# A change to a kernel

A Trainium2 kernel in raw Bass. Each change is traced through the code before it is run; then its result is given, and at the end why.

## The reference

~~~python
import numpy as np
import jax
import jax.numpy as jnp
def _softmax(x, axis=-1):
    return jax.nn.softmax(x, axis=axis)
def _gelu(x):
    return jax.nn.gelu(x, approximate=True)
def _silu(x):
    return jax.nn.silu(x)
def _sigmoid(x):
    return jax.nn.sigmoid(x)
def _layernorm(x, axis=-1, eps=1e-05):
    m = jnp.mean(x, axis=axis, keepdims=True)
    v = jnp.var(x, axis=axis, keepdims=True)
    return (x - m) / jnp.sqrt(v + eps)
def _scatter_add(tgt, idx, src, axis=0):
    return tgt.at[idx].add(src)
def _segment_sum(src, seg, n):
    return jax.ops.segment_sum(src, seg, n)
kernel_name = 'mk_rec_standalone_d1_rec_r8_cd14e1'
def setup_inputs(seed: int=0):
    np.random.seed(seed)
    _w = jnp.asarray
    def _rec_inputs():
        import jax
        import jax.numpy as jnp
        _rk = jax.random.key(seed)
        r_F = -7.10856e-05 + 0.999911 * jax.random.normal(jax.random.fold_in(_rk, 1), (2048, 64, 128), jnp.float32)
        return r_F
    r_F = _rec_inputs()
    def _L0_rec_setup():
        import jax, jax.numpy as jnp
        import numpy as np
        B, NF, D = (1024, 64, 128)
        key = jax.random.key(seed)
        k1, k2, k3, k4 = jax.random.split(key, 4)
        F = jax.random.normal(k1, (B, NF, D), dtype=jnp.float32)
        W = jax.random.normal(k2, (NF, NF, D), dtype=jnp.float32) * 0.05
        K_w = jax.random.normal(k3, (D, D), dtype=jnp.float32) * (1.0 / np.sqrt(D))
        Q_w = jax.random.normal(k4, (D, D), dtype=jnp.float32) * (1.0 / np.sqrt(D))
        return {'F': F, 'W': W, 'K_w': K_w, 'Q_w': Q_w}
    _L0_rec_all = _L0_rec_setup()
    _L0_rec_in = {k: v for k, v in _L0_rec_all.items() if k in ('W', 'K_w', 'Q_w')}
    del _L0_rec_all
    return {'r_F': r_F, 'L0_rec_W': _L0_rec_in['W'], 'L0_rec_K_w': _L0_rec_in['K_w'], 'L0_rec_Q_w': _L0_rec_in['Q_w']}
def reference(r_F, L0_rec_W, L0_rec_K_w, L0_rec_Q_w):
    import jax
    import jax.numpy as jnp
    def _L0_rec_ref(F, W, K_w, Q_w):
        import jax, jax.numpy as jnp
        import numpy as np
        B, NF, D = (1024, 64, 128)
        Kf = jnp.einsum('bjd,ed->bje', F, K_w)
        S = jnp.einsum('bid,bjd->bij', F, Kf)
        out = jnp.einsum('bij,ijd->bid', S, W)
        out = out + jnp.einsum('bid,ed->bie', F, Q_w)
        return out
    y = _L0_rec_ref(r_F, L0_rec_W, L0_rec_K_w, L0_rec_Q_w)
    return y
_drawn_inputs = setup_inputs
def setup_inputs(seed=0):
    import zlib
    import numpy as np
    out = dict(_drawn_inputs(seed))
    spreads = {}
    factors = {}
    for name, (base, spread) in spreads.items():
        noise = np.random.default_rng([zlib.crc32(name.encode()), seed]).standard_normal(out[name].shape)
        drawn = base * np.exp(spread * noise) if base else spread * noise
        out[name] = jnp.asarray(drawn.astype(out[name].dtype))
    for name, factor in factors.items():
        out[name] = (out[name] * factor).astype(out[name].dtype)
    return out
~~~

## The kernel

This version passes the check below.

~~~python
from contextlib import ExitStack
import concourse.bass as bass
from concourse import mybir
F32 = mybir.dt.float32
F32R = mybir.dt.float32r
ALU = mybir.AluOpType
COPY = mybir.ActivationFunctionType.Copy
P = 128
D = 128
N = 64
B = 2048
TILES = B // P
UNITS = 8
UB = P // UNITS
TOK = UB * N
KP = UB // 2
HALF = N // 2
IR = HALF // UNITS
BANK = 512
CK = BANK // (2 * N)
CHUNKS = UNITS * TOK // BANK
FIRST = 4
PIECES = FIRST * TOK // BANK
PAIRS = UNITS // 2
RING = 6
SPLIT = 3
OBUF = 5
WARM = 8
FILL = {2: 50}
FILL.update((t, 108) for t in range(3, TILES))
BOTH = [v for v in range(FIRST, TILES * UNITS) if v in (4, 5) or v >= UNITS and v % UNITS in (0, 4, 6)]
def build(nc, f_0, f_t, k_t, q_t, w, out):
    with ExitStack() as ctx:
        def sbuf(name, shape, dt=F32):
            return ctx.enter_context(nc.sbuf_tensor(name, shape, dt))
        def psum(name, shape):
            return ctx.enter_context(nc.psum_tensor(name, shape, F32))
        def sem(name):
            return ctx.enter_context(nc.semaphore(name))
        f_ring = sbuf("f_ring", [D, RING, 2, KP, 2, N])
        f_hi = sbuf("f_hi", [D, SPLIT, TOK], F32R)
        f_lo = sbuf("f_lo", [D, SPLIT, TOK], F32R)
        kf = sbuf("kf", [D, UNITS, KP, 2, N])
        s_t = sbuf("s_t", [P, HALF, P])
        w_sb = sbuf("w_sb", [P, HALF, D])
        q_out = sbuf("q_out", [D, 2, N, P])
        o_sb = sbuf("o_sb", [D, OBUF, 2, IR * P])
        k_raw, q_raw = s_t[:, 0, :], s_t[:, 1, :]
        k_hi = sbuf("k_hi", [D, D], F32R)
        k_lo = sbuf("k_lo", [D, D], F32R)
        q_hi = sbuf("q_hi", [D, D], F32R)
        q_lo = sbuf("q_lo", [D, D], F32R)
        zeros = f_hi[:, 2, 0:BANK]
        ps = psum("ps", [P, 8, BANK])
        f_half = [sem(f"f_half{n}") for n in range(4)]
        f_first = [sem(f"f_first{n}") for n in range(PIECES)]
        f_in = [sem(f"f_in{n}") for n in range(RING)]
        k_in, q_in, w_in = sem("k_in"), sem("q_in"), sem("w_in")
        o_stored = [sem(f"o_stored{n}") for n in range(OBUF)]
        zeros_done = sem("zeros_done")
        khi_done, klo_done = sem("khi_done"), sem("klo_done")
        qhi_done, qlo_done = sem("qhi_done"), sem("qlo_done")
        fhi_first, fhi_dve, flo_first = sem("fhi_first"), sem("fhi_dve"), sem("flo_first")
        fhi_done, flo_done = sem("fhi_done"), sem("flo_done")
        k_done, kf_copied = sem("k_done"), sem("kf_copied")
        q_done, q_copied = sem("q_done"), sem("q_copied")
        s_done, s_copied, s_copied_act = sem("s_done"), sem("s_copied"), sem("s_copied_act")
        o_done, out_done, out_half = sem("o_done"), sem("out_done"), sem("out_half")
        def wait(eng, semaphore, count):
            if count > 0:
                eng.wait_ge(semaphore, count)
        def f_cols(c):
            return f_ring[:, c // 4, c // 2 % 2, c % 2 * CK:(c % 2 + 1) * CK, :, :].rearrange("d k h i -> d (k h i)")
        def f_half_cols(h):
            return f_ring[:, 0, 0, h * (CK // 2):(h + 1) * (CK // 2), :, :].rearrange("d k h i -> d (k h i)")
        def half_cols(h):
            return slice(h * (BANK // 2), (h + 1) * (BANK // 2))
        def piece_cols(c):
            return slice(c % 2 * BANK, (c % 2 + 1) * BANK)
        def f_unit(v):
            return f_ring[:, v // 2 % RING, v % 2, :, :, :].rearrange("d k h i -> d (k h i)")
        def f_loads(v):
            return v // 2 // RING + (1 if v // 2 % RING >= 2 else 0)
        def scores_of(p):
            return ps[:, 2 * p:2 * p + 2, :].rearrange("p e (k s m) -> p s m (e k)", k=KP, s=2)
        def same_cols(p):
            return slice(2 * p * KP, 2 * (p + 1) * KP)
        def cross_cols(p):
            return slice(N + 2 * p * KP, N + 2 * (p + 1) * KP)
        def scores_of_unit(e):
            return ps[:, e, :].rearrange("p (k s m) -> p s m k", k=KP, s=2)
        def same_unit(e):
            return slice(e * KP, (e + 1) * KP)
        def cross_unit(e):
            return slice(N + e * KP, N + (e + 1) * KP)
        lower, upper = slice(0, N), slice(N, P)
        block = ctx.enter_context(nc.Block())
        @block.sync
        def _(sp):
            def load_half(h):
                sp.dma_start(f_half_cols(h), f_0[h // 2, :, half_cols(h % 2)]).then_inc(f_half[h], 16)
            def load_first(c):
                sp.dma_start(f_cols(c), f_0[c, :, :]).then_inc(f_first[c], 16)
            def load_f(p):
                sp.dma_start(f_ring[:, p % RING, :, :, :, :].rearrange("d u k h i -> d (u k h i)"),
                             f_t[p, :, :]).then_inc(f_in[p % RING], 16)
            def load_next(t, j):
                p = t * PAIRS + j + RING
                if p < TILES * PAIRS:
                    if j == 0:
                        sp.wait_ge(s_done, t * UNITS + 7)
                    else:
                        sp.wait_ge(s_done, t * UNITS + 2 * j + 2)
                        sp.wait_ge(k_done, (t + 1) * CHUNKS + 4 * j - 2)
                    load_f(p)
            def store(t, k):
                n = t * UNITS + k
                sp.wait_ge(out_done, n + 1)
                sp.dma_start(out[t, k, :, :],
                             o_sb[:, n % OBUF, :, :].rearrange("d s n -> d (s n)")).then_inc(o_stored[n % OBUF], 16)
            load_half(0)
            load_half(2)
            load_half(3)
            for c in range(2, PIECES):
                load_first(c)
            for p in range(2, RING):
                load_f(p)
            sp.dma_start(w_sb[:, :, :].rearrange("j m d -> j (m d)"), w).then_inc(w_in, 16)
            for t in range(TILES):
                if t >= 1:
                    for k in range(4, UNITS):
                        store(t - 1, k)
                for j in range(PAIRS):
                    load_next(t, j)
                if t < TILES - 1:
                    for k in range(4):
                        store(t, k)
            t = TILES - 1
            slot = t * UNITS % OBUF
            sp.wait_ge(out_half, 1)
            sp.dma_start(out[t, 0, :, 0:IR * P], o_sb[:, slot, 0, :]).then_inc(o_stored[slot], 16)
            sp.wait_ge(out_done, t * UNITS + 1)
            sp.dma_start(out[t, 0, :, IR * P:2 * IR * P], o_sb[:, slot, 1, :]).then_inc(o_stored[slot], 16)
            for k in range(1, UNITS):
                store(t, k)
            for n in range(OBUF):
                uses = len(range(n, TILES * UNITS, OBUF)) + (1 if n == slot else 0)
                sp.wait_ge(o_stored[n], 16 * uses)
        @block.scalar
        def _(act):
            def split_half(h):
                act.wait_ge(f_half[h], 16)
                nc.scalar.activation(f_hi[:, 0, half_cols(h)], f_half_cols(h), COPY).then_inc(fhi_first, 1)
            def split_first(c):
                act.wait_ge(f_first[c], 16)
                wait(act, q_done, 2 * (c // 2 - SPLIT) + 2)
                nc.scalar.activation(f_hi[:, c // 2 % SPLIT, piece_cols(c)], f_cols(c), COPY).then_inc(fhi_first, 1)
            def split_f(v):
                if v >= TILES * UNITS:
                    return
                act.wait_ge(f_in[v // 2 % RING], 16 * f_loads(v))
                act.wait_ge(q_done, 2 * (v - SPLIT) + 2)
                nc.scalar.activation(f_hi[:, v % SPLIT, :], f_unit(v), COPY).then_inc(fhi_done, 1)
            def copy_kf(t, c):
                act.wait_ge(k_done, t * CHUNKS + c + 1)
                nc.scalar.activation(kf[:, c // 2, c % 2 * CK:(c % 2 + 1) * CK, :, :].rearrange("d k h i -> d (k h i)"),
                                     ps[:, 2 * c % 8, :], COPY).then_inc(kf_copied, 1)
            def copy_q(t, c):
                act.wait_ge(q_done, t * CHUNKS + c + 1)
                if c == 0:
                    wait(act, out_done, (t - 1) * UNITS)
                at = c * CK
                nc.scalar.activation(
                    q_out[:, t % 2, :, :].rearrange("d i (h b) -> d i h b", h=2)[:, :, :, at:at + CK],
                    ps[:, (2 * c + 1) % 8, :].rearrange("d (k h i) -> d i h k", k=CK, h=2),
                    COPY).then_inc(q_copied, 1)
            def copy_s(t, p):
                act.wait_ge(s_done, t * UNITS + 2 * p + 2)
                src, same, cross = scores_of(p), same_cols(p), cross_cols(p)
                nc.scalar.activation(s_t[:, :, same], src[:, 0, :, :], COPY)
                nc.scalar.activation(s_t[upper, :, cross], src[lower, 1, :, :], COPY)
                nc.scalar.activation(s_t[lower, :, cross], src[upper, 1, :, :], COPY).then_inc(s_copied_act, 1)
            act.dma_start(k_raw, k_t).then_inc(k_in, 16)
            act.dma_start(f_half_cols(1), f_0[0, :, half_cols(1)]).then_inc(f_half[1], 16)
            act.dma_start(q_raw, q_t).then_inc(q_in, 16)
            act.wait_ge(k_in, 16)
            nc.scalar.activation(k_hi[:, :], k_raw, COPY).then_inc(khi_done, 1)
            split_half(0)
            split_half(1)
            act.wait_ge(q_in, 16)
            nc.scalar.activation(q_hi[:, :], q_raw, COPY).then_inc(qhi_done, 1)
            split_half(2)
            split_half(3)
            copy_kf(0, 0)
            copy_q(0, 0)
            split_first(3)
            copy_kf(0, 1)
            copy_q(0, 1)
            copy_kf(0, 2)
            split_first(5)
            copy_q(0, 2)
            copy_kf(0, 3)
            copy_q(0, 3)
            split_first(7)
            for c in range(4, CHUNKS):
                copy_kf(0, c)
                copy_q(0, c)
                if c == 7:
                    split_f(6)
                if c == 9:
                    split_f(7)
                if c == 13:
                    split_f(9)
            split_f(10)
            for t in range(1, TILES):
                copy_s(t - 1, 1)
                copy_s(t - 1, 3)
                for c in range(CHUNKS):
                    copy_kf(t, c)
                    copy_q(t, c)
                    if c % 4 == 1:
                        split_f(t * UNITS + 3 + c // 2)
                split_f((t + 1) * UNITS + 2)
            t, e = TILES - 1, UNITS - 1
            copy_s(t, 1)
            copy_s(t, 2)
            act.wait_ge(s_done, t * UNITS + e + 1)
            src, same, cross = scores_of_unit(e), same_unit(e), cross_unit(e)
            nc.scalar.activation(s_t[:, :, same], src[:, 0, :, :], COPY)
            nc.scalar.activation(s_t[upper, :, cross], src[lower, 1, :, :], COPY)
            nc.scalar.activation(s_t[lower, :, cross], src[upper, 1, :, :], COPY).then_inc(s_copied_act, 1)
        @block.vector
        def _(dve):
            def low_half(h):
                dve.wait_ge(fhi_first, h + 1)
                nc.vector.tensor_tensor(f_lo[:, 0, half_cols(h)], f_half_cols(h), f_hi[:, 0, half_cols(h)].bitcast(F32),
                                        ALU.subtract).then_inc(flo_first, 1)
            def low_piece(c):
                slot, cols = c // 2 % SPLIT, piece_cols(c)
                nc.vector.tensor_tensor(f_lo[:, slot, cols], f_cols(c), f_hi[:, slot, cols].bitcast(F32),
                                        ALU.subtract).then_inc(flo_first, 1)
            def low_first(c):
                dve.wait_ge(fhi_first, (c + 7) // 2)
                low_piece(c)
            def both_first(c):
                dve.wait_ge(f_first[c], 16)
                wait(dve, q_done, 2 * (c // 2 - SPLIT) + 2)
                if c == 4:
                    dve.wait_ge(k_done, 1)
                nc.vector.tensor_copy(f_hi[:, c // 2 % SPLIT, piece_cols(c)], f_cols(c)).then_inc(fhi_dve, 1)
                dve.wait_ge(fhi_dve, c // 2)
                low_piece(c)
            def low_unit(v):
                nc.vector.tensor_tensor(f_lo[:, v % SPLIT, :], f_unit(v), f_hi[:, v % SPLIT, :].bitcast(F32),
                                        ALU.subtract).then_inc(flo_done, 1)
            def low_f(v):
                if v >= TILES * UNITS:
                    return
                dve.wait_ge(fhi_done, sum(1 for x in range(FIRST, v + 1) if x not in BOTH))
                low_unit(v)
            def both_f(v):
                if v >= TILES * UNITS:
                    return
                dve.wait_ge(f_in[v // 2 % RING], 16 * f_loads(v))
                dve.wait_ge(q_done, 2 * (v - SPLIT) + 2)
                nc.vector.tensor_copy(f_hi[:, v % SPLIT, :], f_unit(v)).then_inc(fhi_dve, 1)
                dve.wait_ge(fhi_dve, 3 + sum(1 for x in BOTH if x <= v))
                low_unit(v)
            def copy_s(t, p):
                dve.wait_ge(s_done, t * UNITS + 2 * p + 2)
                src, same, cross = scores_of(p), same_cols(p), cross_cols(p)
                nc.vector.tensor_copy(s_t[:, :, same], src[:, 0, :, :])
                nc.vector.tensor_copy(s_t[upper, :, cross], src[lower, 1, :, :])
                nc.vector.tensor_copy(s_t[lower, :, cross], src[upper, 1, :, :]).then_inc(s_copied, 1)
            def sum_out(t, k):
                n = t * UNITS + k
                dve.wait_ge(o_done, n + 1)
                if k == 0:
                    dve.wait_ge(q_copied, (t + 1) * CHUNKS)
                again = 1 if n - OBUF == (TILES - 1) * UNITS else 0
                wait(dve, o_stored[n % OBUF], (n // OBUF + again) * 16)
                bank = 2 * k % 8
                nc.vector.tensor_tensor(
                    o_sb[:, n % OBUF, :, :], ps[:, bank:bank + 2, :],
                    q_out[:, t % 2, :, :].rearrange("d (s m) b -> d s (m b)", s=2)[:, :, k * IR * P:(k + 1) * IR * P],
                    ALU.add).then_inc(out_done, 1)
            def half_sum(k, half):
                t, bank = TILES - 1, 2 * k % 8
                n = t * UNITS + k
                return nc.vector.tensor_tensor(
                    o_sb[:, n % OBUF, half, :], ps[:, bank + half, :],
                    q_out[:, t % 2, half * HALF + k * IR:half * HALF + (k + 1) * IR, :].rearrange("d m b -> d (m b)"),
                    ALU.add)
            nc.vector.memset(zeros.bitcast(F32), 0.0).then_inc(zeros_done, 1)
            dve.wait_ge(khi_done, 1)
            nc.vector.tensor_tensor(k_lo[:, :], k_raw, k_hi[:, :].bitcast(F32),
                                    ALU.subtract).then_inc(klo_done, 1)
            low_half(0)
            low_half(1)
            dve.wait_ge(qhi_done, 1)
            nc.vector.tensor_tensor(q_lo[:, :], q_raw, q_hi[:, :].bitcast(F32),
                                    ALU.subtract).then_inc(qlo_done, 1)
            low_half(2)
            low_half(3)
            for c in range(2, PIECES, 2):
                both_first(c)
                low_first(c + 1)
            both_f(4)
            both_f(5)
            low_f(6)
            low_f(7)
            both_f(8)
            low_f(9)
            for t in range(TILES - 1):
                v = (t + 1) * UNITS
                copy_s(t, 0)
                low_f(v + 2)
                copy_s(t, 2)
                low_f(v + 3)
                both_f(v + 4)
                low_f(v + 5)
                both_f(v + 6)
                low_f(v + 7)
                both_f(v + 8)
                low_f(v + 9)
                for k in range(UNITS):
                    sum_out(t, k)
            t = TILES - 1
            copy_s(t, 0)
            e = UNITS - 2
            dve.wait_ge(s_done, t * UNITS + e + 1)
            src, same, cross = scores_of_unit(e), same_unit(e), cross_unit(e)
            nc.vector.tensor_copy(s_t[:, :, same], src[:, 0, :, :])
            nc.vector.tensor_copy(s_t[upper, :, cross], src[lower, 1, :, :])
            nc.vector.tensor_copy(s_t[lower, :, cross], src[upper, 1, :, :]).then_inc(s_copied, 1)
            n = t * UNITS
            dve.wait_ge(o_done, n + 1)
            dve.wait_ge(q_copied, TILES * CHUNKS)
            dve.wait_ge(o_stored[n % OBUF], n // OBUF * 16)
            half_sum(0, 0).then_inc(out_half, 1)
            half_sum(0, 1).then_inc(out_done, 1)
            for k in range(1, UNITS):
                sum_out(t, k)
        @block.tensor
        def _(pe):
            def three(dst, w_hi, w_lo, hi, lo):
                nc.tensor.matmul(dst, w_hi[:, :], hi, start=True, stop=False)
                nc.tensor.matmul(dst, w_hi[:, :], lo, start=False, stop=False)
                return nc.tensor.matmul(dst, w_lo[:, :], hi, start=False, stop=True)
            def k_product(c):
                three(ps[:, 2 * c % 8, :], k_hi, k_lo, f_hi[:, c // 2 % SPLIT, piece_cols(c)],
                      f_lo[:, c // 2 % SPLIT, piece_cols(c)]).then_inc(k_done, 1)
            def q_product(c):
                three(ps[:, (2 * c + 1) % 8, :], q_hi, q_lo, f_hi[:, c // 2 % SPLIT, piece_cols(c)],
                      f_lo[:, c // 2 % SPLIT, piece_cols(c)]).then_inc(q_done, 1)
            def k_halves(c):
                for h in range(2):
                    pe.wait_ge(flo_first, 2 * c + h + 1)
                    ins = three(ps[:, 2 * c, half_cols(h)], k_hi, k_lo, f_hi[:, 0, half_cols(2 * c + h)],
                                f_lo[:, 0, half_cols(2 * c + h)])
                ins.then_inc(k_done, 1)
            def project(t):
                for c in range(CHUNKS):
                    n = t * CHUNKS + c
                    if n < 2:
                        k_halves(n)
                        if n == 0:
                            pe.wait_ge(qlo_done, 1)
                        q_product(n)
                        continue
                    if n < PIECES:
                        pe.wait_ge(flo_first, n + 3)
                    elif n % 2 == 0:
                        pe.wait_ge(flo_done, n // 2 - FIRST + 1)
                    if c >= 4:
                        pe.wait_ge(kf_copied, n - 3)
                    elif t >= 1:
                        pe.wait_ge(s_copied_act if c % 2 else s_copied, (t - 1) * 2 + c // 2 + 1)
                    k_product(n)
                    if c >= 4:
                        pe.wait_ge(q_copied, n - 3)
                    q_product(n)
                    for x in range(FILL.get(t, 0) * c // CHUNKS, FILL.get(t, 0) * (c + 1) // CHUNKS):
                        pe.wait_ge(zeros_done, 1)
            def scores(t, e):
                v = t * UNITS + e
                for k in range(KP):
                    for h in range(2):
                        rows = f_ring[:, v // 2 % RING, v % 2, k, h, :].rearrange("d (s m) -> d s m", s=2)
                        if h:
                            rows = rows[:, ::-1, :]
                        ins = nc.tensor.matmul(ps[h * N:(h + 1) * N, e, k * N:(k + 1) * N],
                                               kf[:, e, k, h, :], rows, start=True, stop=True)
                ins.then_inc(s_done, 1)
            def scores_tile(t):
                for e in range(UNITS):
                    if t == 0:
                        pe.wait_ge(kf_copied, max(2 * e + 2, 13 + e // 2))
                        if e % 2:
                            pe.wait_ge(q_copied, 13 + e // 2)
                    elif e % 2 == 0:
                        pe.wait_ge(out_done, (t - 1) * UNITS + 5 + e // 2)
                    scores(t, e)
            def row_block(t, k):
                bank = 2 * k % 8
                for x in range(IR):
                    m = k * IR + x
                    for s in range(2):
                        half = slice(s * N, (s + 1) * N)
                        cols = s_t[half, m, :].rearrange("p (h b) -> p h b", h=2)
                        if s:
                            cols = cols[:, ::-1, :]
                        ins = nc.tensor.matmul(ps[:, bank + s, x * P:(x + 1) * P], w_sb[half, m, :], cols,
                                               start=True, stop=True)
                ins.then_inc(o_done, 1)
            def rows_tile(t):
                if t == 0:
                    pe.wait_ge(w_in, 16)
                if t == TILES - 1:
                    pe.wait_ge(s_copied, 2 * t + 2)
                    pe.wait_ge(s_copied_act, 2 * t + 3)
                for k in range(UNITS):
                    if k >= 4:
                        pe.wait_ge(out_done, t * UNITS + k - 3)
                    elif t < TILES - 1:
                        pe.wait_ge(kf_copied, (t + 1) * CHUNKS + 13 + k)
                        pe.wait_ge(q_copied, (t + 1) * CHUNKS + 13 + k)
                    row_block(t, k)
            pe.wait_ge(zeros_done, 1)
            for n in range(WARM):
                nc.tensor.matmul(ps[:, 0, :], zeros[:, 0:P], zeros, start=True, stop=True)
            pe.wait_ge(klo_done, 1)
            project(0)
            for t in range(TILES):
                scores_tile(t)
                if t < TILES - 1:
                    project(t + 1)
                rows_tile(t)
def kernel(r_F, L0_rec_W, L0_rec_K_w, L0_rec_Q_w):
    import numpy as np
    import concourse.bacc as bacc
    from concourse.bass_utils import run_bass_kernel_spmd
    f = np.asarray(r_F).reshape(B // (2 * UB), 2 * TOK, D)
    arrays = {
        "f_0": np.ascontiguousarray(f[:2].reshape(PIECES, BANK, D).transpose(0, 2, 1)),
        "f_t": np.ascontiguousarray(f.transpose(0, 2, 1)),
        "k_t": np.ascontiguousarray(np.asarray(L0_rec_K_w).T),
        "q_t": np.ascontiguousarray(np.asarray(L0_rec_Q_w).T),
        "w": np.ascontiguousarray(np.asarray(L0_rec_W).reshape(2, HALF, N, D).transpose(0, 2, 1, 3)).reshape(P, HALF * D),
    }
    nc = bacc.Bacc("TRN2", target_bir_lowering=False, num_devices=1, dynamic_dma_scratch_size=1024)
    args = [nc.dram_tensor(n, a.shape, F32, kind="ExternalInput").ap() for n, a in arrays.items()]
    out = nc.dram_tensor("out", (TILES, UNITS, D, 2 * IR * P), F32, kind="ExternalOutput").ap()
    build(nc, *args, out)
    r = run_bass_kernel_spmd(nc, [arrays], core_ids=[0])
    o = np.asarray(r.results[0]["out"]).reshape(TILES, UNITS, D, 2, IR, 2, N)
    return np.ascontiguousarray(o.transpose(0, 6, 5, 3, 1, 4, 2)).reshape(B, N, D)
~~~

## The check

Each version is built for the chip and then run in the instruction-level simulator with its race detector on. The run must end, and the outputs must be finite and agree with the reference within bounds. A version can fail by a data race, a semaphore race, a deadlock, NaN or inf, wrong values, a read of memory that it has not written, or a refusal by the build. The simulator fills memory that was never written with NaN and refuses most reads of bytes that still belong to an earlier tile.

## Change 1, to the kernel above

~~~diff
--- before.py
+++ after.py
@@ -25,11 +25,13 @@
 RING = 6
 SPLIT = 3
 OBUF = 5
-WARM = 8
-FILL = {2: 50}
+WARM = 6
+HALVES = (TILES - 2, UNITS - 1)
+HALVED = HALVES[0] * UNITS + HALVES[1]
+FILL = {1: 0, 2: 50}
 FILL.update((t, 108) for t in range(3, TILES))
 BOTH = [v for v in range(FIRST, TILES * UNITS) if v in (4, 5) or v >= UNITS and v % UNITS in (0, 4, 6)]
-def build(nc, f_0, f_t, k_t, q_t, w, out):
+def build(nc, f_t, k_t, q_t, w, out):
     with ExitStack() as ctx:
         def sbuf(name, shape, dt=F32):
             return ctx.enter_context(nc.sbuf_tensor(name, shape, dt))
@@ -51,9 +53,10 @@
         q_hi = sbuf("q_hi", [D, D], F32R)
         q_lo = sbuf("q_lo", [D, D], F32R)
         zeros = f_hi[:, 2, 0:BANK]
+        s_last = f_ring[:, RING - 2:RING, :, :, :, :].rearrange("d r u k h i -> d (r u k h i)").rearrange(
+            "p (m b) -> p m b", b=P)
         ps = psum("ps", [P, 8, BANK])
-        f_half = [sem(f"f_half{n}") for n in range(4)]
-        f_first = [sem(f"f_first{n}") for n in range(PIECES)]
+        f_piece, f_second = [sem("f_piece0"), sem("f_piece1")], sem("f_second")
         f_in = [sem(f"f_in{n}") for n in range(RING)]
         k_in, q_in, w_in = sem("k_in"), sem("q_in"), sem("w_in")
         o_stored = [sem(f"o_stored{n}") for n in range(OBUF)]
@@ -80,15 +83,27 @@
         def f_unit(v):
             return f_ring[:, v // 2 % RING, v % 2, :, :, :].rearrange("d k h i -> d (k h i)")
         def f_loads(v):
-            return v // 2 // RING + (1 if v // 2 % RING >= 2 else 0)
-        def scores_of(p):
-            return ps[:, 2 * p:2 * p + 2, :].rearrange("p e (k s m) -> p s m (e k)", k=KP, s=2)
+            return v // 2 // RING + (1 if v // 2 % RING else 0)
+        def wait_first(eng, c):
+            if c < 2:
+                eng.wait_ge(f_piece[c], 16)
+            elif c < 4:
+                eng.wait_ge(f_second, 16)
+            else:
+                eng.wait_ge(f_in[1], 16)
+        def score_bank(t, e):
+            return (e + (6 if t == TILES - 1 else 0)) % 8
+        def scores_of(t, p):
+            bank = score_bank(t, 2 * p)
+            return ps[:, bank:bank + 2, :].rearrange("p e (k s m) -> p s m (e k)", k=KP, s=2)
+        def scores_in(t):
+            return s_last if t == TILES - 1 else s_t
         def same_cols(p):
             return slice(2 * p * KP, 2 * (p + 1) * KP)
         def cross_cols(p):
             return slice(N + 2 * p * KP, N + 2 * (p + 1) * KP)
         def scores_of_unit(e):
-            return ps[:, e, :].rearrange("p (k s m) -> p s m k", k=KP, s=2)
+            return ps[:, score_bank(TILES - 1, e), :].rearrange("p (k s m) -> p s m k", k=KP, s=2)
         def same_unit(e):
             return slice(e * KP, (e + 1) * KP)
         def cross_unit(e):
@@ -97,10 +112,8 @@
         block = ctx.enter_context(nc.Block())
         @block.sync
         def _(sp):
-            def load_half(h):
-                sp.dma_start(f_half_cols(h), f_0[h // 2, :, half_cols(h % 2)]).then_inc(f_half[h], 16)
-            def load_first(c):
-                sp.dma_start(f_cols(c), f_0[c, :, :]).then_inc(f_first[c], 16)
+            def load_piece(c):
+                sp.dma_start(f_cols(c), f_t[0, :, c * BANK:(c + 1) * BANK]).then_inc(f_piece[c], 16)
             def load_f(p):
                 sp.dma_start(f_ring[:, p % RING, :, :, :, :].rearrange("d u k h i -> d (u k h i)"),
                              f_t[p, :, :]).then_inc(f_in[p % RING], 16)
@@ -115,15 +128,19 @@
                     load_f(p)
             def store(t, k):
                 n = t * UNITS + k
+                if (t, k) == HALVES:
+                    for x, done in enumerate((out_half, out_done)):
+                        sp.wait_ge(done, 1 if x == 0 else n + 1)
+                        sp.dma_start(out[t, k, :, x * BANK:(x + 1) * BANK],
+                                     o_sb[:, n % OBUF, x, :]).then_inc(o_stored[n % OBUF], 16)
+                    return
                 sp.wait_ge(out_done, n + 1)
                 sp.dma_start(out[t, k, :, :],
                              o_sb[:, n % OBUF, :, :].rearrange("d s n -> d (s n)")).then_inc(o_stored[n % OBUF], 16)
-            load_half(0)
-            load_half(2)
-            load_half(3)
-            for c in range(2, PIECES):
-                load_first(c)
-            for p in range(2, RING):
+            load_piece(0)
+            load_piece(1)
+            sp.dma_start(f_unit(1), f_t[0, :, TOK:2 * TOK]).then_inc(f_second, 16)
+            for p in range(1, RING):
                 load_f(p)
             sp.dma_start(w_sb[:, :, :].rearrange("j m d -> j (m d)"), w).then_inc(w_in, 16)
             for t in range(TILES):
@@ -132,27 +149,20 @@
                         store(t - 1, k)
                 for j in range(PAIRS):
                     load_next(t, j)
-                if t < TILES - 1:
-                    for k in range(4):
-                        store(t, k)
-            t = TILES - 1
-            slot = t * UNITS % OBUF
-            sp.wait_ge(out_half, 1)
-            sp.dma_start(out[t, 0, :, 0:IR * P], o_sb[:, slot, 0, :]).then_inc(o_stored[slot], 16)
-            sp.wait_ge(out_done, t * UNITS + 1)
-            sp.dma_start(out[t, 0, :, IR * P:2 * IR * P], o_sb[:, slot, 1, :]).then_inc(o_stored[slot], 16)
-            for k in range(1, UNITS):
-                store(t, k)
+                for k in range(4):
+                    store(t, k)
+            for k in range(4, UNITS):
+                store(TILES - 1, k)
             for n in range(OBUF):
-                uses = len(range(n, TILES * UNITS, OBUF)) + (1 if n == slot else 0)
+                uses = len(range(n, TILES * UNITS, OBUF)) + (1 if n == HALVED % OBUF else 0)
                 sp.wait_ge(o_stored[n], 16 * uses)
         @block.scalar
         def _(act):
             def split_half(h):
-                act.wait_ge(f_half[h], 16)
+                wait_first(act, h // 2)
                 nc.scalar.activation(f_hi[:, 0, half_cols(h)], f_half_cols(h), COPY).then_inc(fhi_first, 1)
             def split_first(c):
-                act.wait_ge(f_first[c], 16)
+                wait_first(act, c)
                 wait(act, q_done, 2 * (c // 2 - SPLIT) + 2)
                 nc.scalar.activation(f_hi[:, c // 2 % SPLIT, piece_cols(c)], f_cols(c), COPY).then_inc(fhi_first, 1)
             def split_f(v):
@@ -176,12 +186,11 @@
                     COPY).then_inc(q_copied, 1)
             def copy_s(t, p):
                 act.wait_ge(s_done, t * UNITS + 2 * p + 2)
-                src, same, cross = scores_of(p), same_cols(p), cross_cols(p)
-                nc.scalar.activation(s_t[:, :, same], src[:, 0, :, :], COPY)
-                nc.scalar.activation(s_t[upper, :, cross], src[lower, 1, :, :], COPY)
-                nc.scalar.activation(s_t[lower, :, cross], src[upper, 1, :, :], COPY).then_inc(s_copied_act, 1)
+                src, dst, same, cross = scores_of(t, p), scores_in(t), same_cols(p), cross_cols(p)
+                nc.scalar.activation(dst[:, :, same], src[:, 0, :, :], COPY)
+                nc.scalar.activation(dst[upper, :, cross], src[lower, 1, :, :], COPY)
+                nc.scalar.activation(dst[lower, :, cross], src[upper, 1, :, :], COPY).then_inc(s_copied_act, 1)
             act.dma_start(k_raw, k_t).then_inc(k_in, 16)
-            act.dma_start(f_half_cols(1), f_0[0, :, half_cols(1)]).then_inc(f_half[1], 16)
             act.dma_start(q_raw, q_t).then_inc(q_in, 16)
             act.wait_ge(k_in, 16)
             nc.scalar.activation(k_hi[:, :], k_raw, COPY).then_inc(khi_done, 1)
@@ -226,9 +235,9 @@
             copy_s(t, 2)
             act.wait_ge(s_done, t * UNITS + e + 1)
             src, same, cross = scores_of_unit(e), same_unit(e), cross_unit(e)
-            nc.scalar.activation(s_t[:, :, same], src[:, 0, :, :], COPY)
-            nc.scalar.activation(s_t[upper, :, cross], src[lower, 1, :, :], COPY)
-            nc.scalar.activation(s_t[lower, :, cross], src[upper, 1, :, :], COPY).then_inc(s_copied_act, 1)
+            nc.scalar.activation(s_last[:, :, same], src[:, 0, :, :], COPY)
+            nc.scalar.activation(s_last[upper, :, cross], src[lower, 1, :, :], COPY)
+            nc.scalar.activation(s_last[lower, :, cross], src[upper, 1, :, :], COPY).then_inc(s_copied_act, 1)
         @block.vector
         def _(dve):
             def low_half(h):
@@ -243,7 +252,7 @@
                 dve.wait_ge(fhi_first, (c + 7) // 2)
                 low_piece(c)
             def both_first(c):
-                dve.wait_ge(f_first[c], 16)
+                wait_first(dve, c)
                 wait(dve, q_done, 2 * (c // 2 - SPLIT) + 2)
                 if c == 4:
                     dve.wait_ge(k_done, 1)
@@ -268,29 +277,31 @@
                 low_unit(v)
             def copy_s(t, p):
                 dve.wait_ge(s_done, t * UNITS + 2 * p + 2)
-                src, same, cross = scores_of(p), same_cols(p), cross_cols(p)
-                nc.vector.tensor_copy(s_t[:, :, same], src[:, 0, :, :])
-                nc.vector.tensor_copy(s_t[upper, :, cross], src[lower, 1, :, :])
-                nc.vector.tensor_copy(s_t[lower, :, cross], src[upper, 1, :, :]).then_inc(s_copied, 1)
+                src, dst, same, cross = scores_of(t, p), scores_in(t), same_cols(p), cross_cols(p)
+                nc.vector.tensor_copy(dst[:, :, same], src[:, 0, :, :])
+                nc.vector.tensor_copy(dst[upper, :, cross], src[lower, 1, :, :])
+                nc.vector.tensor_copy(dst[lower, :, cross], src[upper, 1, :, :]).then_inc(s_copied, 1)
             def sum_out(t, k):
                 n = t * UNITS + k
                 dve.wait_ge(o_done, n + 1)
                 if k == 0:
                     dve.wait_ge(q_copied, (t + 1) * CHUNKS)
-                again = 1 if n - OBUF == (TILES - 1) * UNITS else 0
+                again = 1 if n - OBUF == HALVED else 0
                 wait(dve, o_stored[n % OBUF], (n // OBUF + again) * 16)
                 bank = 2 * k % 8
                 nc.vector.tensor_tensor(
                     o_sb[:, n % OBUF, :, :], ps[:, bank:bank + 2, :],
                     q_out[:, t % 2, :, :].rearrange("d (s m) b -> d s (m b)", s=2)[:, :, k * IR * P:(k + 1) * IR * P],
                     ALU.add).then_inc(out_done, 1)
-            def half_sum(k, half):
-                t, bank = TILES - 1, 2 * k % 8
-                n = t * UNITS + k
-                return nc.vector.tensor_tensor(
-                    o_sb[:, n % OBUF, half, :], ps[:, bank + half, :],
-                    q_out[:, t % 2, half * HALF + k * IR:half * HALF + (k + 1) * IR, :].rearrange("d m b -> d (m b)"),
-                    ALU.add)
+            def sum_halves(t, k):
+                n, bank = t * UNITS + k, 2 * k % 8
+                dve.wait_ge(o_done, n + 1)
+                dve.wait_ge(o_stored[n % OBUF], n // OBUF * 16)
+                for x in range(2):
+                    nc.vector.tensor_tensor(
+                        o_sb[:, n % OBUF, x, :], ps[:, bank + x, :],
+                        q_out[:, t % 2, x * HALF + k * IR:x * HALF + (k + 1) * IR, :].rearrange("d m b -> d (m b)"),
+                        ALU.add).then_inc(out_half if x == 0 else out_done, 1)
             nc.vector.memset(zeros.bitcast(F32), 0.0).then_inc(zeros_done, 1)
             dve.wait_ge(khi_done, 1)
             nc.vector.tensor_tensor(k_lo[:, :], k_raw, k_hi[:, :].bitcast(F32),
@@ -324,22 +335,18 @@
                 both_f(v + 8)
                 low_f(v + 9)
                 for k in range(UNITS):
-                    sum_out(t, k)
+                    if (t, k) != HALVES:
+                        sum_out(t, k)
             t = TILES - 1
             copy_s(t, 0)
             e = UNITS - 2
             dve.wait_ge(s_done, t * UNITS + e + 1)
             src, same, cross = scores_of_unit(e), same_unit(e), cross_unit(e)
-            nc.vector.tensor_copy(s_t[:, :, same], src[:, 0, :, :])
-            nc.vector.tensor_copy(s_t[upper, :, cross], src[lower, 1, :, :])
-            nc.vector.tensor_copy(s_t[lower, :, cross], src[upper, 1, :, :]).then_inc(s_copied, 1)
-            n = t * UNITS
-            dve.wait_ge(o_done, n + 1)
-            dve.wait_ge(q_copied, TILES * CHUNKS)
-            dve.wait_ge(o_stored[n % OBUF], n // OBUF * 16)
-            half_sum(0, 0).then_inc(out_half, 1)
-            half_sum(0, 1).then_inc(out_done, 1)
-            for k in range(1, UNITS):
+            nc.vector.tensor_copy(s_last[:, :, same], src[:, 0, :, :])
+            nc.vector.tensor_copy(s_last[upper, :, cross], src[lower, 1, :, :])
+            nc.vector.tensor_copy(s_last[lower, :, cross], src[upper, 1, :, :]).then_inc(s_copied, 1)
+            sum_halves(*HALVES)
+            for k in range(UNITS):
                 sum_out(t, k)
         @block.tensor
         def _(pe):
@@ -354,10 +361,14 @@
                 three(ps[:, (2 * c + 1) % 8, :], q_hi, q_lo, f_hi[:, c // 2 % SPLIT, piece_cols(c)],
                       f_lo[:, c // 2 % SPLIT, piece_cols(c)]).then_inc(q_done, 1)
             def k_halves(c):
-                for h in range(2):
-                    pe.wait_ge(flo_first, 2 * c + h + 1)
-                    ins = three(ps[:, 2 * c, half_cols(h)], k_hi, k_lo, f_hi[:, 0, half_cols(2 * c + h)],
-                                f_lo[:, 0, half_cols(2 * c + h)])
+                for h in range(2 * c, 2 * c + 2):
+                    dst, cols = ps[:, 2 * c, half_cols(h % 2)], half_cols(h)
+                    pe.wait_ge(fhi_first, h + 1)
+                    nc.tensor.matmul(dst, k_hi[:, :], f_hi[:, 0, cols], start=True, stop=False)
+                    pe.wait_ge(klo_done, 1)
+                    nc.tensor.matmul(dst, k_lo[:, :], f_hi[:, 0, cols], start=False, stop=False)
+                    pe.wait_ge(flo_first, h + 1)
+                    ins = nc.tensor.matmul(dst, k_hi[:, :], f_lo[:, 0, cols], start=False, stop=True)
                 ins.then_inc(k_done, 1)
             def project(t):
                 for c in range(CHUNKS):
@@ -389,7 +400,7 @@
                         rows = f_ring[:, v // 2 % RING, v % 2, k, h, :].rearrange("d (s m) -> d s m", s=2)
                         if h:
                             rows = rows[:, ::-1, :]
-                        ins = nc.tensor.matmul(ps[h * N:(h + 1) * N, e, k * N:(k + 1) * N],
+                        ins = nc.tensor.matmul(ps[h * N:(h + 1) * N, score_bank(t, e), k * N:(k + 1) * N],
                                                kf[:, e, k, h, :], rows, start=True, stop=True)
                 ins.then_inc(s_done, 1)
             def scores_tile(t):
@@ -399,7 +410,7 @@
                         if e % 2:
                             pe.wait_ge(q_copied, 13 + e // 2)
                     elif e % 2 == 0:
-                        pe.wait_ge(out_done, (t - 1) * UNITS + 5 + e // 2)
+                        pe.wait_ge(out_done, (t - 1) * UNITS + (4 if t == TILES - 1 else 5) + e // 2)
                     scores(t, e)
             def row_block(t, k):
                 bank = 2 * k % 8
@@ -407,7 +418,7 @@
                     m = k * IR + x
                     for s in range(2):
                         half = slice(s * N, (s + 1) * N)
-                        cols = s_t[half, m, :].rearrange("p (h b) -> p h b", h=2)
+                        cols = scores_in(t)[half, m, :].rearrange("p (h b) -> p h b", h=2)
                         if s:
                             cols = cols[:, ::-1, :]
                         ins = nc.tensor.matmul(ps[:, bank + s, x * P:(x + 1) * P], w_sb[half, m, :], cols,
@@ -416,33 +427,39 @@
             def rows_tile(t):
                 if t == 0:
                     pe.wait_ge(w_in, 16)
-                if t == TILES - 1:
-                    pe.wait_ge(s_copied, 2 * t + 2)
-                    pe.wait_ge(s_copied_act, 2 * t + 3)
-                for k in range(UNITS):
-                    if k >= 4:
-                        pe.wait_ge(out_done, t * UNITS + k - 3)
-                    elif t < TILES - 1:
+                for k in range(UNITS if t < TILES - 2 else UNITS - 1):
+                    if k < 4:
                         pe.wait_ge(kf_copied, (t + 1) * CHUNKS + 13 + k)
                         pe.wait_ge(q_copied, (t + 1) * CHUNKS + 13 + k)
+                    else:
+                        pe.wait_ge(out_done, t * UNITS + k - 3)
+                    row_block(t, k)
+            def rows_end():
+                t = TILES - 1
+                pe.wait_ge(s_copied, 2 * t + 1)
+                row_block(*HALVES)
+                pe.wait_ge(s_copied, 2 * t + 2)
+                pe.wait_ge(s_copied_act, 2 * t + 3)
+                for k in range(UNITS):
+                    if k >= 3:
+                        pe.wait_ge(out_done, t * UNITS + k - 3)
                     row_block(t, k)
             pe.wait_ge(zeros_done, 1)
             for n in range(WARM):
                 nc.tensor.matmul(ps[:, 0, :], zeros[:, 0:P], zeros, start=True, stop=True)
-            pe.wait_ge(klo_done, 1)
             project(0)
             for t in range(TILES):
                 scores_tile(t)
                 if t < TILES - 1:
                     project(t + 1)
-                rows_tile(t)
+                    rows_tile(t)
+            rows_end()
 def kernel(r_F, L0_rec_W, L0_rec_K_w, L0_rec_Q_w):
     import numpy as np
     import concourse.bacc as bacc
     from concourse.bass_utils import run_bass_kernel_spmd
     f = np.asarray(r_F).reshape(B // (2 * UB), 2 * TOK, D)
     arrays = {
-        "f_0": np.ascontiguousarray(f[:2].reshape(PIECES, BANK, D).transpose(0, 2, 1)),
         "f_t": np.ascontiguousarray(f.transpose(0, 2, 1)),
         "k_t": np.ascontiguousarray(np.asarray(L0_rec_K_w).T),
         "q_t": np.ascontiguousarray(np.asarray(L0_rec_Q_w).T),
~~~

### Trace

1. The diff, hunk by hunk.
 - Constants: WARM is 6. HALVES = (14, 7) and HALVED = 119 are new. FILL[1] = 0 equals the old default. `build` loses `f_0`.
 - `s_last` is a view of `f_ring` slots 4 and 5. `f_half` and `f_first` become `f_piece[0..1]` and `f_second`, and pieces 4..7 use `f_in[1]`.
 - `f_loads`, `wait_first`, `score_bank`, `scores_of(t, p)` and `scores_in` are new or changed.
 - SP: `load_piece`, a second-unit load, `load_f` from p=1, a split store for (14, 7), and a changed tail.
 - ACT and DVE: the first waits change, the last tile's score copies go to `s_last`, and `sum_halves` replaces `half_sum`.
 - PE: `k_halves` is reordered, tile 15 uses rotated score banks and smaller `out_done` counts, row block (14, 7) moves into `rows_end`, and the `klo_done` wait before `project(0)` goes.
 - Host: the `f_0` array is removed.

2. First loads. The arrays are now f_t, k_t, q_t, w, which matches `build(nc, f_t, k_t, q_t, w, out)`. `f_t[0, :, c*512:(c+1)*512]` for c = 0, 1 has the same columns as the old `f_0[c]`. `f_unit(1)` takes columns 1024..2047 and fills `f_ring[:, 0, 1]`, which is `f_cols(2)` and `f_cols(3)`. `load_f(1)` fills `f_cols(4..7)`. Halves h = 0..3 wait on `f_piece[h // 2]`: h=1 now comes with piece 0, so removing the ACT queue load leaves nothing unwritten.

3. Load counts. Slot 0 has no `load_f(0)`; pair 6 is its first `f_in[0]` increment, and `f_loads(12)` = 1 + 0 = 1. Slot 1 has pair 1 and then pair 7: `f_loads(14)` = 1 + 1 = 2, which is 32. Slot 3 holds the last pair, 63: 10 + 1 = 11 loads (pairs 3, 9, ..., 63), which agrees. Can pair 7's increments meet the early `f_in[1] >= 16` waits? Pair 7 is issued after `k_done >= 18`. That count needs `flo_first` for chunk 7, hence ACT's `split_first(7)` and DVE's `both_first(6)`, both past their waits. Closed. DVE's `low_half` does not wait on `f_piece`, but `fhi_first >= h + 1` comes from an ACT instruction behind that wait.

4. `k_halves`. The first product reads `k_hi` after `wait_ge(fhi_first, h + 1)` only. Is `k_hi` finished? ACT issues `activation(k_hi...)` and then `split_half(0)`, whose completion raises `fhi_first`. The Trainium skill's page on the tensor engine calls ACT's queue strict FIFO. That speaks of the queue, so completion deserves a second look: in `copy_s` a single increment on the third activation already publishes the first two to PE. The passing kernel therefore shows that the checker treats an ACT increment as covering earlier ACT writes. `k_lo` is guarded by `wait_ge(klo_done, 1)`, and `f_lo` by `flo_first >= h + 1`.
 The group is start, middle, stop over one half bank; the second half's start comes after the first group has ended, so cleared bits harm nothing. `q_product(0)` keeps `qlo_done`, and `q_lo` does not wait on PE, so no cycle forms. Six WARM matmuls read `zeros`; `both_first(4)` overwrites that region only after `k_done >= 1`, which comes after them on PE.
 `s_t` rows 0 and 1 hold the raw weights; ACT first overwrites them after `s_done`, behind PE's waits on `klo_done` and `qlo_done`.

5. `s_last`. Two ring slots hold 2·2·8·2·64 = 4096 elements, equal to 32·128, and are contiguous, so the view is legal with m = 32. Who still uses slots 4 and 5? Tile 15 has pairs 60..63 in slots 0..3. Slots 4 and 5 last receive pairs 58 and 59, units 116..119 of tile 14. `load_next` at t=14 loads only 62 and 63, into slots 2 and 3, and at t=15 nothing. The last readers are the tile 14 scores and the splits. DVE's first write waits `s_done >= 122`, behind all tile 14 scores on PE; ACT waits 124. ACT's split reads of 117 and 119 reach DVE by `fhi_done`; DVE's reads reach ACT through `flo_done`, PE and `s_done`. The loads' completion was awaited before those splits. No reader is open.
 Coverage of the 64 same columns: pair 0 gives 0..15, pair 1 16..31, pair 2 32..47, unit 6 48..55, unit 7 56..63. The cross columns mirror this, so every byte is written before it is read.

6. Tile 15 score banks. e = 0..7 map to 6, 7, 0, 1, 2, 3, 4, 5; pair slices 6:8, 0:2, 2:4 never wrap. PE waits `out_done` 116, 117, 118, 119 at e = 0, 2, 4, 6. Count 116 means `sum_out(14, 3)` has read banks 6,7; 117 is k=4, banks 0,1; 118 is k=5, banks 2,3; 119 is k=6, banks 4,5. All match, and 119 is reachable without (14, 7). Projection banks were drained: `rows_tile(14)` at k=3 waits both copied counts at 240 + 16 = 256.

7. The deferred block. `rows_tile(14)` runs k = 0..6. `rows_end` waits `s_copied >= 31`: 30 from tiles 0..14 plus `copy_s(15, 0)`, which empties banks 6,7, exactly those of k=7. Its input `s_t` rows 28..31 still belong to tile 14, because tile 15 writes only `s_last`. Its `q_out` slot 0 is not rewritten, since tile 15 writes slot 1 after `out_done >= 112`. `o_done` becomes 120 as `sum_halves` asks.

8. Remaining row blocks. `s_copied >= 32` and `s_copied_act >= 33` equal the totals (30 + 2 and 30 + 3). Blocks 0, 1, 2 use banks 0..5, already copied. k=3 waits `out_done >= 120`, set by the second instruction of `sum_halves`, so banks 6,7 are free. k=4 waits 121 (sum of k=0, banks 0,1); k=7 waits 124 (k=3, banks 6,7). No PSUM bank is shared by two engines at once.

9. Output slots. n=119 uses slot 4 and waits 23·16 = 368: stores 4, 9, ..., 114 number 23. The split store adds 32, giving 400. `sum_out(15, 4)`, n=124, waits (24 + 1)·16 = 400. Do two stores in flight on one semaphore leave a false pass? Only the full sum of both reaches 400. The final wait is (25 + 1)·16 = 416, correct. Other slots have `again` = 0.

10. Deadlock. SP at t=15 stores 116..118, then waits `out_half` and `out_done >= 120`, then stores 120..127. DVE runs `copy_s(15, 0)`, unit 6, `sum_halves`, then the tile 15 sums. PE finishes all scores before `rows_end`; `sum_halves` needs o_stored counts from store 114, in tile 14's first four stores, already passed by SP. ACT's last copies need only `s_done`. No cycle closes.

11. Weighing. No fault was found. The riskiest new access is the write of `s_last` over ring slots 4 and 5, closed by `wait_ge(s_done, t * UNITS + 2 * p + 2)` together with `if p < TILES * PAIRS`. Next is the unguarded-looking `k_hi` read, ordered by `fhi_first`. The forecast is that the changed kernel passes.

Verdict before the run: it passes the check (chance of passing: 94 in 100).

### Result

The version passed the check.

## Why change 1 passed

A near version failed with a data race:

~~~text
PsumBankConflict: PSUM bank conflict (core 0): DVE READ(ps) and the earlier PE WRITE(ps) both use PSUM bank 6, partitions 0-31, and nothing orders them: the earlier instruction is PE instruction #4555 and engine DVE is only synchronized with PE instructions through #4552.
Prior Instruction I-9707 :  PE Matmult out=[dt.float32@ps_set+3456:[[4096, 128], [1, 128]]] in=[dt.float32@s_t_set+3968:[[4096, 64], [1, 128]], dt.float32@w_sb_set+3968:[[4096, 64], [1, 128]]] start_tensor_calc=True stop_tensor_calc=True tile_size=(64, 128) tile_position=(0, 0) 
[cut]
~~~

From that version to this one (the hunks that bear on the fault; 2 others are left out):

~~~diff
--- before.py
+++ after.py
@@ -297,12 +296,10 @@
             def sum_halves(t, k):
                 n, bank = t * UNITS + k, 2 * k % 8
+                dve.wait_ge(o_done, n + 1)
                 dve.wait_ge(o_stored[n % OBUF], n // OBUF * 16)
                 for x in range(2):
-                    dve.wait_ge(o_half if x == 0 else o_done, 1 if x == 0 else n + 1)
                     nc.vector.tensor_tensor(
-                        o_sb[:, n % OBUF, x, :].rearrange("d (s b) -> d s b", s=2),
-                        ps[:, bank:bank + 2, x * 2 * P:(x + 1) * 2 * P],
-                        q_out[:, t % 2, :, :].rearrange("d (s m) b -> d s (m b)", s=2)[
-                            :, :, (k * IR + 2 * x) * P:(k * IR + 2 * x + 2) * P],
+                        o_sb[:, n % OBUF, x, :], ps[:, bank + x, :],
+                        q_out[:, t % 2, x * HALF + k * IR:x * HALF + (k + 1) * IR, :].rearrange("d m b -> d (m b)"),
                         ALU.add).then_inc(out_half if x == 0 else out_done, 1)
             nc.vector.memset(zeros.bitcast(F32), 0.0).then_inc(zeros_done, 1)
@@ -427,6 +424,4 @@
                         ins = nc.tensor.matmul(ps[:, bank + s, x * P:(x + 1) * P], w_sb[half, m, :], cols,
                                                start=True, stop=True)
-                    if (t, k) == HALVES and x == 1:
-                        ins.then_inc(o_half, 1)
                 ins.then_inc(o_done, 1)
             def rows_tile(t):
~~~

The change could most easily break in banks 6 and 7, where row block (14, 7) is now computed inside `rows_end` and drained by `sum_halves`. The line that keeps it right is `dve.wait_ge(o_done, n + 1)`, placed before either sum. With n = 119 it asks for 120, and the only increment that reaches 120 sits on the block's last matmul (x = 3, s = 1), so PE has finished both banks before DVE reads one. The later reuse by block (15, 3) waits for `out_done` 120, which the second sum raises.

The near version raised `o_half` at `x == 1` and let DVE read `ps[:, bank:bank + 2, ...]` while PE still had x = 2 and 3 to write into the same two banks. The message fits. `ps_set+3456` is 6·512 + 384, that is bank 6, column block x = 3, and `s_t_set+3968` is row 31, the last row of k = 7. From #4552 (x = 1, s = 1) to #4555 is three matmuls, which lands on x = 3, s = 0. The columns read and written were disjoint.

The deciding rule is that PSUM must be ordered by bank and partitions, not by address. The message applies it, and the Trainium skill's PSUM page states the same rule per bank and 32-partition quadrant.

On a chip. No chip run of this version is shown, and a pass in the simulator leaves that open.

The trace in hindsight. The forecast was right. Step 7 with step 8 decided it: `o_done` reaches 120 only with the whole block, and `out_done >= 120` guards the reuse of banks 6 and 7. Step 7 mentions the `o_done` wait only in passing and does not ask whether DVE could read while PE is still inside the block, which is the fault of the near version. Recounted and correct are 368, 400 and 416 on output slot 4, the score banks 6, 7, 0 to 5, and the totals 32 and 33. Step 4 inferred from the passing kernel that one ACT increment covers earlier ACT writes; the pass settles that `k_hi` read for the simulator only.

To carry over. When a PSUM drain is cut in two so that it can start early, check that the semaphore of the first part follows the producer's last write to every bank and 32-partition quadrant that part reads, or that the producer's later writes there wait for that read, even where the columns are disjoint.
